# A change to a kernel

A Trainium2 kernel in Tile for eight cores. Each change is traced through the code before it is run; then its result is given, and at the end why.

## The inputs

From the reference program:

~~~python
kernel_name = 'mk_seq_preln_d1_jaxref_r4_4f9719'
~~~

The reference program's inputs, by name, type and shape, before any split over the cores:

~~~text
L0_attn_x: bfloat16 [8, 512, 256]
L0_attn_Wq: bfloat16 [256, 256]
L0_attn_bq: bfloat16 [256]
L0_attn_Wk: bfloat16 [256, 256]
L0_attn_bk: bfloat16 [256]
L0_attn_Wv: bfloat16 [256, 256]
L0_attn_bv: bfloat16 [256]
L0_attn_Wo: bfloat16 [256, 256]
L0_attn_bo: bfloat16 [256]
L0_ffn_gate_w: bfloat16 [16, 256]
L0_ffn_Wg: bfloat16 [16, 1024, 256]
L0_ffn_Wu: bfloat16 [16, 1024, 256]
L0_ffn_Wd: bfloat16 [16, 256, 1024]
L0_ffn_Sg: bfloat16 [512, 256]
L0_ffn_Su: bfloat16 [512, 256]
L0_ffn_Sd: bfloat16 [256, 512]
~~~

## The kernel

This version passes the check below.

~~~python
import numpy as np
import ml_dtypes
from concourse import mybir
import concourse.bass as bass
AF = mybir.ActivationFunctionType
ALU = mybir.AluOpType
AX = mybir.AxisListType
BF = mybir.dt.bfloat16
F32 = mybir.dt.float32
I32 = mybir.dt.int32
ALL = ("core_a", "core_b", "hbm")
RG = [list(range(8))]
NEG = -1.0e30
ROW = 144
T_SEARCH = 16
PASSES = 4
def input_shard_spec():
    return {
        "L0_attn_x": (ALL, None, None),
        "L0_ffn_Wg": (ALL, None, None),
        "L0_ffn_Wu": (ALL, None, None),
        "L0_ffn_Wd": (ALL, None, None),
    }
def _const_tables():
    p = np.arange(128)[:, None]
    cols, off = {"A": [], "B": [], "C": []}, {}
    def put(tb, name, a):
        off[name] = (tb, sum(c.shape[1] for c in cols[tb]), a.shape[1])
        cols[tb].append(a.astype(np.float32))
    put("A", "ident", (p == np.arange(128)[None]).astype(np.float32))
    put("A", "bm", (p // 16 == np.arange(8)[None]).astype(np.float32))
    put("A", "bm4", ((p % 64) // 16 == np.arange(4)[None]).astype(np.float32))
    put("A", "e0", np.repeat((p == 0), 16, 1).astype(np.float32))
    put("A", "ones", np.ones((128, 128)))
    c = np.arange(130)[None]
    r = p % 64
    band = np.where(c < 65, (c == 0) | (c - 1 >= r), (c == 65) | (c - 66 <= r))
    for name in ("mid", "0", "3"):
        hs = []
        for half in range(2):
            ok = band
            if name == "0":
                ok = ok & ~((c == 0) & ((half == 0) | (r == 0)))
                if half == 0:
                    ok = ok & ~((c > 0) & (c < 65))
            if name == "3" and half == 1:
                ok = ok & ~(c > 65)
            hs.append(np.where(ok, 0, NEG))
        put("B", "ms_" + name, np.concatenate(hs, 1))
    vb = np.zeros((128, 272))
    for i in range(16):
        vb[i, i * 17:(i + 1) * 17] = 1
    put("B", "vbm", vb)
    put("C", "tri", (p < np.arange(128)[None]).astype(np.float32))
    put("C", "pcol", p.astype(np.float32))
    put("C", "iv", np.repeat(np.arange(32), 32)[None].repeat(128, 0))
    put("C", "iu", np.repeat(np.arange(16), 32)[None].repeat(128, 0))
    put("C", "jj", np.arange(32)[None].repeat(128, 0))
    return {k: np.concatenate(v, 1).astype(ml_dtypes.bfloat16) for k, v in cols.items()}, off
def kernel(tc, ins, outs):
    nc = tc.nc
    V, S, G, PE = nc.vector, nc.scalar, nc.gpsimd, nc.tensor
    ET = mybir.EngineType
    x_in = ins["L0_attn_x"]
    out = outs[0]
    tabs, off = _const_tables()
    ctab = {k: nc.inline_tensor(v, name="ctab" + k) for k, v in tabs.items()}
    fio = np.zeros((128, 2 * T_SEARCH), np.float32)
    fio[:] = np.tile(np.arange(T_SEARCH), 2)[None]
    ftab = nc.inline_tensor(fio, name="ftab")
    em = np.zeros((8, 128, 2, 16), np.float32)
    for c in range(8):
        for e in range(2):
            em[c, :, e, 2 * c + e] = 1.0
    etab = nc.inline_tensor(em.reshape(8, 128, 32), name="etab")
    pid = nc.sync.partition_id()
    from contextlib import ExitStack
    with ExitStack() as st:
        sb = st.enter_context(tc.tile_pool(name="sb", bufs=1))
        wk = st.enter_context(tc.tile_pool(name="wk", bufs=2))
        ps = st.enter_context(tc.tile_pool(name="ps", bufs=1, space=bass.MemoryType.PSUM))
        dr = st.enter_context(tc.tile_pool(name="dr", bufs=1, space=bass.MemoryType.DRAM))
        def T(shape, dt, name):
            return sb.tile(shape, dt, name=name)
        def psS(dt=F32):
            return ps.tile([128, 512 if dt == F32 else 1024], dt, name="psS", tag="S", bufs=5)
        def psX(dt=F32):
            return ps.tile([128, 512 if dt == F32 else 1024], dt, name="psX", tag="mx", bufs=2)
        def psO(dt=F32):
            return ps.tile([128, 512 if dt == F32 else 1024], dt, name="psO", tag="O", bufs=1)
        def psM(dt=F32):
            flip[0] ^= 1
            return psX(dt) if flip[0] else psO(dt)
        flip = [0]
        S.preload_act_table_set("natural_log_exp_and_others")
        xt = T([128, 4, 256], BF, "xt")
        W = {n: T([128, 2, 256], BF, n) for n in ("Wq", "Wk", "Wv", "Wo")}
        cts = {k: T([128, v.shape[1]], BF, "ct" + k) for k, v in tabs.items()}
        bqc = T([128, 2], BF, "bqc")
        brow = T([1, 2, 256], BF, "brow")
        gw = T([16, 256], BF, "gw")
        ft = T([128, 2 * T_SEARCH], F32, "ft")
        emask = T([128, 2, 16], F32, "emask")
        def ldw(eng, n):
            eng.dma_start(out=W[n][:], in_=ins["L0_attn_" + n].rearrange("(k p) d -> p k d", p=128))
        nc.sync.dma_start(out=xt[:], in_=x_in[0].rearrange("(t p) d -> p t d", p=128))
        S.dma_start(out=cts["A"][:], in_=ctab["A"][:])
        ldw(nc.sync, "Wk")
        ldw(S, "Wq")
        nc.sync.dma_start(out=bqc[:], in_=ins["L0_attn_bq"][:].rearrange("(g p) -> p g", p=128))
        ldw(nc.sync, "Wv")
        S.dma_start(out=cts["B"][:], in_=ctab["B"][:])
        for i, n in enumerate(("bv", "bo")):
            nc.sync.dma_start(out=brow[:, i, :], in_=ins["L0_attn_" + n][:].unsqueeze(0))
        ldw(nc.sync, "Wo")
        nc.sync.dma_start(out=gw[:], in_=ins["L0_ffn_gate_w"][:])
        nc.sync.dma_start(out=ft[:], in_=ftab[:])
        nc.sync.dma_start(out=emask[:].rearrange("p a b -> p (a b)"), in_=etab[bass.ds(pid, 1)].rearrange("o p c -> (o p) c"))
        def C(name, rows=128):
            tb, o, n = off[name]
            return cts[tb][0:rows, o:o + n]
        ident, ones = C("ident"), C("ones")
        iof = ft[:, 0:2 * T_SEARCH]
        SgT = T([128, 2, 512], BF, "SgT")
        SuT = T([128, 2, 512], BF, "SuT")
        SdT = T([128, 4, 256], BF, "SdT")
        WgT = [T([128, 2, 1024], BF, f"WgT{e}") for e in range(2)]
        WuT = [T([128, 2, 1024], BF, f"WuT{e}") for e in range(2)]
        WdT = [T([128, 8, 256], BF, f"WdT{e}") for e in range(2)]
        ctr = [dr.tile([8, 4, 128, 256], BF, name=f"ctr{e}") for e in range(2)]
        ctr_flat = [c[:].rearrange("r t p d -> (r t p d)").rearrange("(a p f) -> a p f", p=128, f=2048) for c in ctr]
        zz = T([128, 2048], BF, "zz")
        late = [(SgT, ins["L0_ffn_Sg"][:]), (SuT, ins["L0_ffn_Su"][:]), (SdT, ins["L0_ffn_Sd"][:])]
        for e in range(2):
            late += [(WgT[e], ins["L0_ffn_Wg"][e]), (WuT[e], ins["L0_ffn_Wu"][e]), (WdT[e], ins["L0_ffn_Wd"][e])]
        def late_dma(n):
            for _ in range(n):
                if late:
                    a, b = late.pop(0)
                    nc.sync.dma_start_transpose(out=a[:], in_=b)
        def late_zero(a):
            nc.sync.dma_start(out=ctr_flat[a // 4][a % 4], in_=zz[:])
        KT = T([128, 2, 512], BF, "KT")
        KM = T([128, 2, 4, 640], BF, "KM")
        eps = T([128, 1], F32, "eps")
        Q016 = T([128, 48], BF, "Q016")
        Va = T([128, 4, 272], BF, "Va")
        Vs = T([128, 5, 272], BF, "Vs")
        VR = T([128, 2, 4, 16, 17], BF, "VR")
        cb = T([128, 6], F32, "cb")
        V.memset(eps[:], 1e-5)
        G.tensor_copy(cb[:, 2:6], C("bm4"))
        G.tensor_scalar(cb[:, 0:2], bqc[:], 0.25, None, op0=ALU.mult)
        G.memset(KM[:, :, :, 0:64], 0.0); G.memset(KM[:, :, :, 576:640], 0.0)
        G.memset(Q016[:], 0.0)
        G.memset(VR[:], 0.0)
        G.memset(zz[:], 0.0)
        G.memset(Va[:].rearrange("p t (h d) -> p t h d", d=17)[:, :, :, 16:17], 1.0)
        G.memset(Vs[0:64, 0, :], 0.0); G.memset(Vs[64:128, 4, :], 0.0)
        man = st.enter_context(ExitStack())
        man.enter_context(tc.manual_schedule(engines={ET.PE, ET.Activation, ET.DVE, ET.SP}))
        late_dma(6)
        wz = T([128, 512], BF, "wz")
        V.memset(wz[:], 0.0)
        pw_ = psX()
        for _ in range(12):
            PE.matmul(pw_[:], lhsT=wz[:, 0:128], rhs=wz[:], start=True, stop=True)
        def layernorm_stats(src, mv, t, pfx):
            s6 = wk.tile([128, 6], F32, name=pfx + "s6")
            V.bn_stats(s6[:], src)
            V.bn_aggr(mv[:, t, :], s6[:])
        def rstd_of(mv, rstd, sl):
            l = wk.tile([128, 4], F32, name="lnv")
            S.activation(l[:, sl], mv[:, sl, 1], AF.Ln, bias=eps[:])
            S.activation(rstd[:, sl], l[:, sl], AF.Exp, scale=-0.5)
        mv1, rs1 = T([128, 4, 2], F32, "mv1"), T([128, 4], F32, "rs1")
        xn = T([128, 4, 256], BF, "xn")
        for t in range(4):
            layernorm_stats(xt[:, t, :], mv1, t, "a")
            rstd_of(mv1, rs1, slice(t, t + 1))
        for t in range(4):
            V.tensor_scalar(xn[:, t, :], xt[:, t, :], mv1[:, t, 0:1], rs1[:, t:t + 1], op0=ALU.subtract, op1=ALU.mult)
        xnT = T([128, 2, 512], BF, "xnT")
        pt = psM(BF)
        for t in range(4):
            for k in range(2):
                PE.transpose(pt[:, k * 512 + t * 128:k * 512 + t * 128 + 128], xn[:, t, k * 128:(k + 1) * 128], ident)
        V.tensor_copy(xnT[:].rearrange("p k t -> p (k t)"), pt[:])
        QT = T([128, 2, 512], BF, "QT")
        orow = C("ones", 1)
        def qk(g):
            pq = [psS(), psS()]
            for which, n in enumerate(("Wk", "Wq")):
                for k in range(2):
                    PE.matmul(pq[which][:], lhsT=W[n][:, k, g * 128:(g + 1) * 128], rhs=xnT[:, k, :], start=(k == 0), stop=(k == 1))
            S.activation(KT[:, g, :], pq[0][:], AF.Copy)
            S.activation(QT[:, g, :], pq[1][:], AF.Identity, scale=0.25, bias=cb[:, g:g + 1])
        def kmask(g, r0):
            for r in range(r0, r0 + 2):
                V.tensor_scalar(KM[:, g, r, 64:576], KT[:, g, :], cb[:, 2 + r:3 + r], None, op0=ALU.mult)
        va4, vs4 = Va[:].rearrange("p t (h d) -> p t h d", d=17), Vs[:].rearrange("p t (h d) -> p t h d", d=17)
        def vproj(tp):
            pv = psS().rearrange("p (i c) -> p i c", c=256)
            for ti in range(2):
                t = 2 * tp + ti
                for k in range(2):
                    PE.matmul(pv[:, ti, :], lhsT=xnT[:, k, t * 128:(t + 1) * 128], rhs=W["Wv"][:, k, :], start=(k == 0), stop=False)
                PE.matmul(pv[:, ti, :], lhsT=orow, rhs=brow[:, 0, :], start=False, stop=True)
            S.activation(va4[:, 2 * tp:2 * tp + 2, :, 0:16], pv.rearrange("p t (h d) -> p t h d", d=16), AF.Copy)
        def vshift():
            nc.sync.dma_start(out=Vs[0:64, 1:5, :], in_=Va[64:128, 0:4, :])
            nc.sync.dma_start(out=Vs[64:128, 0:4, :], in_=Va[0:64, 0:4, :])
            G.tensor_copy(VR[0:64, 1, 0:3, 0::2], va4[0:64, 1:4, 0::2])
            G.tensor_copy(VR[64:128, 0, 1:4, 1::2], va4[64:128, 0:3, 1::2])
            G.tensor_copy(VR[0:64, 0, :, 0::2], vs4[0:64, 1:5, 0::2])
            G.tensor_copy(VR[64:128, 1, :, 1::2], vs4[64:128, 0:4, 1::2])
        bm = C("bm")
        V0 = T([16, 272], BF, "V0")
        m0, l0, rl0 = T([16, 1], F32, "m0"), T([16, 1], F32, "l0"), T([16, 1], F32, "rl0")
        P0 = T([16, 512], BF, "P0")
        P0T = T([128, 64], BF, "P0T")
        T0 = T([16, 272], BF, "T0")
        row0 = T([1, 272], BF, "row0")
        gwT = T([128, 2, 16], BF, "gwT")
        sgw = T([128, 16], F32, "sgw")
        def pre_v0():
            pv0 = psX()
            PE.matmul(pv0[0:16, 0:272], lhsT=C("e0"), rhs=Va[:, 0], start=True, stop=True)
            V.tensor_tensor(V0[:], pv0[0:16, 0:272], C("vbm", 16), op=ALU.mult)
        def pre_a():
            V.tensor_tensor(Q016[:].rearrange("p (g x) -> p g x", x=24)[:, :, 0:8], QT[:, :, 0:1].to_broadcast([128, 2, 8]), bm.unsqueeze(1).to_broadcast([128, 2, 8]), op=ALU.mult)
        def pre_b():
            p = psX()
            for g in range(2):
                PE.matmul(p[0:16, :], lhsT=Q016[:, g * 16:(g + 1) * 16], rhs=KT[:, g, :], start=(g == 0), stop=(g == 1))
            V.tensor_reduce(m0[:], p[0:16, :], axis=AX.X, op=ALU.max, negate=True)
            S.activation(P0[:], p[0:16, :], AF.Exp, bias=m0[:], accum_out=l0[:])
            V.reciprocal(rl0[:], l0[:])
        def pre_c():
            p = psX(BF)
            for kb in range(4):
                PE.transpose(p[:, kb * 16:(kb + 1) * 16], P0[:, kb * 128:(kb + 1) * 128], ident[0:16, 0:16])
            V.tensor_copy(P0T[:], p[:, 0:64])
        def pre_d():
            p = psX()
            for kb in range(4):
                PE.matmul(p[0:16, 0:272], lhsT=P0T[:, kb * 16:(kb + 1) * 16], rhs=Va[:, kb], start=(kb == 0), stop=(kb == 3))
            V.scalar_tensor_tensor(T0[:], p[0:16, 0:272], rl0[:], C("vbm", 16), op0=ALU.mult, op1=ALU.mult)
        def pre_e():
            p = psX()
            PE.matmul(p[0:1, 0:272], lhsT=ones[0:16, 0:1], rhs=T0[:], start=True, stop=True)
            V.tensor_copy(row0[:], p[0:1, 0:272])
        def pre_gw():
            pgw = psX(BF)
            for k in range(2):
                PE.transpose(pgw[:, 16 * k:16 * k + 16], gw[:, k * 128:(k + 1) * 128], ident[0:16, 0:16])
            V.tensor_copy(gwT[:].rearrange("p k e -> p (k e)"), pgw[:, 0:32])
        def pre_sgw():
            p = psX()
            for k in range(2):
                PE.matmul(p[:, 0:16], lhsT=ones, rhs=gwT[:, k, :], start=(k == 0), stop=(k == 1))
            V.tensor_copy(sgw[:], p[:, 0:16])
        Sp, nms, sgs, ls, PTs, Os, pgTs = {}, {}, {}, {}, {}, {}, {}
        def s_chunk(c):
            b, q4 = c // 4, c % 4
            G8, j0 = q4 // 2, 2 * (q4 % 2)
            if q4 == 0:
                nms[b] = wk.tile([128, 16], F32, name="nm")
                sgs[b] = wk.tile([128, 16], F32, name="sg")
            mk = C("ms_0" if b == 0 else ("ms_3" if b == 3 else "ms_mid")).rearrange("p (h a c) -> p h a c", h=2, c=65)
            p = [psS(), psS()]
            Sp[c] = p
            for hf in range(2):
                for i in range(2):
                    PE.matmul(p[i][64 * hf:64 * hf + 64, :].rearrange("p (j a c) -> p j a c", j=2, c=128)[:, :, :, 0:65],
                              lhsT=ident[64 * i:64 * i + 64, 64 * i:64 * i + 64], rhs=mk[64 * i:64 * i + 64, hf].unsqueeze(1).to_broadcast([64, 2, 2, 65]),
                              start=True, stop=False, skip_group_check=True, tile_position=(64 * i, 64 * hf))
            for j in range(2):
                for hf in range(2):
                    for i in range(2):
                        k0 = 128 * b + 64 * hf
                        PE.matmul(p[i][64 * hf:64 * hf + 64, j * 256 + 1:j * 256 + 193],
                                  lhsT=QT[64 * i:64 * i + 64, G8, k0:k0 + 64], rhs=KM[64 * i:64 * i + 64, G8, j0 + j, k0:k0 + 192],
                                  start=False, stop=True, skip_group_check=True, tile_position=(64 * i, 64 * hf))
            for i in range(2):
                PE.matmul(p[i][:, 0:512:256], lhsT=QT[64 * i:64 * i + 64, G8, 128 * b:128 * b + 128], rhs=KM[64 * i:64 * i + 64, G8, j0:j0 + 2, 64],
                          start=False, stop=True, skip_group_check=True, tile_position=(64 * i, 0))
            nm, sg = [t[b][:, 8 * G8:8 * G8 + 8].rearrange("p (i x) -> p i x", x=4)[:, :, j0:j0 + 2] for t in (nms, sgs)]
            for i in range(2):
                V.tensor_reduce(nm[:, i], p[i][:].rearrange("p (j c) -> p j c", c=256)[:, :, 0:193], axis=AX.X, op=ALU.max, negate=True)
                V.tensor_tensor(sg[:, i], p[i][:, 0:512:256], nm[:, i], op=ALU.add)
        def e_chunk(c):
            b, q4 = c // 4, c % 4
            P = wk.tile([128, 768], BF, name="P", bufs=3)
            for rr in range(4):
                i, j = rr // 2, rr % 2
                h = 8 * (q4 // 2) + 2 * (q4 % 2) + 4 * i + j
                S.activation(P[:, rr * 192:(rr + 1) * 192], Sp[c][i][:, j * 256 + 1:j * 256 + 193], AF.Exp, bias=nms[b][:, h:h + 1])
            PT = wk.tile([128, 6, 128], BF, name="PT", bufs=4)
            PTs[c] = PT
            if c < 14:
                nc.sync.dma_start_transpose(out=PT[:], in_=P[:])
            else:
                Pl[c] = P
            if q4 == 3:
                pgb = wk.tile([128, 16], BF, name="pgb")
                S.activation(pgb[:], sgs[b][:], AF.Exp)
                pgTs[b] = pgb
        def p_tr(c):
            p = [psS(BF), psS(BF)]
            for i in range(6):
                PE.transpose(p[i // 3][:, (i % 3) * 128:(i % 3 + 1) * 128], Pl[c][:, i * 128:(i + 1) * 128], ident)
            V.tensor_copy(PTs[c][:, 0:3, :].rearrange("p a q -> p (a q)"), p[0][:, 0:384])
            if c == 14:
                V.tensor_copy(PTs[c][:, 3:6, :].rearrange("p a q -> p (a q)"), p[1][:, 0:384])
            else:
                S.activation(PTs[c][:, 3:6, :].rearrange("p a q -> p (a q)"), p[1][:, 0:384], AF.Copy)
        Pl = {}
        def pg_fin(b):
            p = psX(BF)
            PE.transpose(p[0:16, 0:128], pgTs[b][:], ident)
            t = wk.tile([16, 128], BF, name="pgT")
            V.tensor_copy(t[:], p[0:16, 0:128])
            pgTs[b] = t
        def pv_chunk(c):
            b, q4 = c // 4, c % 4
            PT = PTs[c]
            if q4 == 0:
                Os[b] = psO()
            O = Os[b]
            for pr in range(2):
                he = 8 * (q4 // 2) + 2 * (q4 % 2) + 4 * pr
                ho = he + 1
                ce, co = slice(he * 17, he * 17 + 17), slice(ho * 17, ho * 17 + 17)
                for hf in range(2):
                    vt = Vs[:, b] if hf == 0 else Va[:, b]
                    PE.matmul(O[64 * hf:64 * hf + 64, ce], lhsT=PT[:, 3 * pr, 64 * hf:64 * hf + 64], rhs=vt[:, ce], start=(q4 == 0 and pr == 0), stop=True, skip_group_check=True, tile_position=(0, 64 * hf))
                for hf in range(2):
                    vt = Va[:, b] if hf == 0 else Vs[:, b + 1]
                    PE.matmul(O[64 * hf:64 * hf + 64, co], lhsT=PT[:, 3 * pr + 2, 64 * hf:64 * hf + 64], rhs=vt[:, co], start=False, stop=True, skip_group_check=True, tile_position=(0, 64 * hf))
                for hf in range(2):
                    PE.matmul(O[64 * hf:64 * hf + 64, he * 17:he * 17 + 34], lhsT=PT[:, 3 * pr + 1, 64 * hf:64 * hf + 64], rhs=VR[:, hf, b, he:he + 2].rearrange("p h d -> p (h d)"), start=False, stop=True, skip_group_check=True, tile_position=(0, 64 * hf))
            if q4 == 3:
                PE.matmul(O[:, 0:272], lhsT=pgTs[b][:], rhs=V0[:], start=False, stop=True, skip_group_check=True)
        x1 = T([128, 4, 256], F32, "x1")
        mv2, rs2 = T([128, 4, 2], F32, "mv2"), T([128, 4], F32, "rs2")
        xr = T([128, 4, ROW], F32, "xr")
        xn2T = T([128, 2, 512], BF, "xn2T")
        sc = T([128, 4, 16], F32, "sc")
        scs = T([128, 8, 4, 2], F32, "scs")
        ons, ots, los = {}, {}, {}
        def tail0(b):
            On = wk.tile([128, 256], BF, name="On")
            O3 = Os[b][:, 0:272].rearrange("p (h d) -> p h d", d=17)
            rec = wk.tile([128, 16, 1], F32, name="rec")
            V.reciprocal(rec[:], O3[:, :, 16:17])
            V.tensor_tensor(On[:].rearrange("p (h d) -> p h d", d=16), O3[:, :, 0:16], rec[:].to_broadcast([128, 16, 16]), op=ALU.mult)
            if b == 0:
                V.tensor_copy(On[0:1, :].rearrange("p (h d) -> p h d", d=16), row0[:].rearrange("p (h d) -> p h d", d=17)[:, :, 0:16])
            ons[b] = On
        def tail1(b):
            pT = psX(BF)
            for k in range(2):
                PE.transpose(pT[:, k * 128:(k + 1) * 128], ons[b][:, k * 128:(k + 1) * 128], ident)
            OT = wk.tile([128, 2, 128], BF, name="OT")
            cp(b, OT[:].rearrange("p k q -> p (k q)"), pT[:, 0:256])
            ots[b] = OT
        def cp(b, o, i):
            if b < 2:
                V.tensor_copy(o, i)
            else:
                S.activation(o, i, AF.Copy)
        def tail2(b):
            pw = psX()
            PE.matmul(pw[:, 0:256], lhsT=orow, rhs=brow[:, 1, :], start=True, stop=False)
            for k in range(2):
                PE.matmul(pw[:, 0:256], lhsT=ots[b][:, k, :], rhs=W["Wo"][:, k, :], start=False, stop=(k == 1))
            V.tensor_tensor(x1[:, b, :], xt[:, b, :], pw[:, 0:256], op=ALU.add)
            xhi = wk.tile([128, 256], BF, name="xhi")
            xlo = wk.tile([128, 256], BF, name="xlo")
            (S.activation(xhi[:], x1[:, b, :], AF.Copy) if b >= 2 else G.tensor_copy(xhi[:], x1[:, b, :]))
            s6 = wk.tile([128, 6], F32, name="bs6")
            V.bn_stats(s6[:], x1[:, b, :])
            E = V if b >= 2 else G
            E.tensor_tensor(xlo[:], x1[:, b, :], xhi[:], op=ALU.subtract)
            V.bn_aggr(mv2[:, b, :], s6[:])
            rstd_of(mv2, rs2, slice(b, b + 1))
            los[b] = (xhi, xlo)
        def tail3(b):
            px = psX(BF)
            for i, t in enumerate(los[b]):
                for k in range(2):
                    PE.transpose(px[:, 256 * i + k * 128:256 * i + (k + 1) * 128], t[:, k * 128:(k + 1) * 128], ident)
            xT = wk.tile([128, 2, 2, 128], BF, name="xT")
            V.tensor_copy(xT[:].rearrange("p a k q -> p (a k q)"), px[:, 0:512])
            los[b] = xT
        def tail4(b):
            pl = psX()
            for a in range(2):
                for k in range(2):
                    PE.matmul(pl[:, 0:16], lhsT=los[b][:, a, k, :], rhs=gwT[:, k, :], start=(a == 0 and k == 0), stop=(a == 1 and k == 1))
            u = wk.tile([128, 16], F32, name="u")
            V.scalar_tensor_tensor(u[:], sgw[:], mv2[:, b, 0:1], pl[:, 0:16], op0=ALU.mult, op1=ALU.subtract)
            lm, nr = wk.tile([128, 1], F32, name="lm"), wk.tile([128, 1], F32, name="nr")
            V.tensor_scalar(nr[:], rs2[:, b:b + 1], -1.0, None, op0=ALU.mult)
            V.tensor_reduce(lm[:], u[:], axis=AX.X, op=ALU.min)
            V.tensor_tensor(lm[:], lm[:], rs2[:, b:b + 1], op=ALU.mult)
            ex = wk.tile([128, 16], F32, name="ex")
            es = wk.tile([128, 1], F32, name="es")
            S.activation(ex[:], u[:], AF.Exp, bias=lm[:], scale=nr[:], accum_out=es[:])
            er = wk.tile([128, 1], F32, name="er")
            V.reciprocal(er[:], es[:])
            V.tensor_scalar(scs[:, :, b, :], ex[:].rearrange("p (s e) -> p s e", e=2), er[:], None, op0=ALU.mult)
            G.tensor_scalar(xr[:, b, 128:144], ex[:], er[:], None, op0=ALU.mult)
        def tail5(b):
            E = V if b >= 2 else G
            E.tensor_scalar(xr[:, b, 0:128].bitcast(BF), x1[:, b, :], mv2[:, b, 0:1], rs2[:, b:b + 1], op0=ALU.subtract, op1=ALU.mult)
        def tail6(b):
            px = psX(BF)
            for k in range(2):
                PE.transpose(px[:, k * 128:(k + 1) * 128], xr[:, b, k * 64:(k + 1) * 64].bitcast(BF), ident)
            cp(b, xn2T[:, :, 128 * b:128 * b + 128], px[:, 0:256].rearrange("p (k q) -> p k q", q=128))
        PVL = 4
        sched = {}
        def at(step, f, *a):
            sched.setdefault(step, []).append((f, a))
        at(0, kmask, 0, 2)
        at(0, qk, 1)
        at(1, kmask, 1, 0)
        at(1, vproj, 0)
        at(1, vproj, 1)
        at(1, vshift)
        at(1, kmask, 1, 2)
        for i, f in enumerate((pre_a, pre_v0, pre_b, pre_c, pre_d, pre_e, pre_gw, pre_sgw)):
            at(max(2, i + 1), f)
        for i in range(3):
            at(4 + 3 * i, late_dma, 1)
        tl = (tail0, tail1, tail2, tail3, tail4, tail5, tail6)
        for b in range(3):
            at(4 * b + 6, pg_fin, b)
            for i, f in enumerate(tl):
                at(4 * b + 3 + PVL + i + (i > 3 and b == 0), f, b)
        drain = [(e_chunk, 15), (tail5, 1), (tail1, 2), (tail6, 1), (p_tr, 14), (pv_chunk, 12), (tail2, 2), (p_tr, 15), (pv_chunk, 13), (tail3, 2), (pv_chunk, 14), (pg_fin, 3),
                 (tail4, 2), (pv_chunk, 15), (tail0, 3), (tail1, 3), (tail2, 3), (tail5, 2), (tail3, 3), (tail4, 3), (tail6, 2), (tail5, 3), (tail6, 3)]
        qk(0)
        kmask(0, 0)
        for s in range(16):
            todo = [x for x in sched.get(s, []) if not (x[0].__name__.startswith("tail") and x[1][0] == 2 and x[0] is not tail0)]
            old = [x for x in todo if x[0] in (tail4, tail5, tail6)]
            new_ = [x for x in todo if x[0] in (tail0, tail1, tail2, tail3)]
            for f, a in old:
                f(*a)
            s_chunk(s)
            if 0 <= s - 1:
                e_chunk(s - 1)
            for f, a in todo:
                if (f, a) not in old and (f, a) not in new_:
                    f(*a)
            if 0 <= s - PVL:
                pv_chunk(s - PVL)
            for f, a in new_:
                f(*a)
        for f, a in drain:
            f(a)
        nc.sync.dma_start(out=cts["C"][:], in_=ctab["C"][:])
        for i in range(8):
            late_zero(i)
        def xchg(o, i, sems_kind, pat, **kw):
            with tc.collective(replica_groups=RG, shared_outs=[o], sems=1) as cc:
                (recv,) = cc.sems
                inc = cc.remote_dma_broadcast_einops(o, i, remote_sem=recv, **{sems_kind: pat}, **kw)
                cc.wait_inc(recv, inc, acquire=[o])
        scr = T([128, 8, 8], F32, "scr")
        xchg(scr[:], scs[:].rearrange("p s t e -> p s (t e)"), "rearrange", "R p S k -> S p R k")
        xg = dr.tile([8, 4, 128, ROW], F32, name="xg")
        xchg(xg[:], xr[:], "repeat", "R p t d -> S R t p d")
        base = T([128, 4, 256], F32, "base")
        hs = T([128, 4, 512], BF, "hs")
        gas, uss = {}, {}
        def sh_g(m):
            p = psS()
            for k in range(2):
                PE.matmul(p[:], lhsT=SgT[:, k, m * 128:(m + 1) * 128], rhs=xn2T[:, k, :], start=(k == 0), stop=(k == 1))
            gas[m] = wk.tile([128, 512], BF, name="gas")
            S.activation(gas[m][:], p[:], AF.Gelu)
        def sh_u(m):
            p = psS()
            for k in range(2):
                PE.matmul(p[:], lhsT=SuT[:, k, m * 128:(m + 1) * 128], rhs=xn2T[:, k, :], start=(k == 0), stop=(k == 1))
            u_ = wk.tile([128, 512], BF, name="uss")
            S.activation(u_[:], p[:], AF.Copy)
            G.tensor_tensor(hs[:, m, :], gas[m][:], u_[:], op=ALU.mult)
        def sh_dn():
            for t in range(4):
                p = psM()
                for m in range(4):
                    PE.matmul(p[:, 0:256], lhsT=hs[:, m, t * 128:(t + 1) * 128], rhs=SdT[:, m, :], start=(m == 0), stop=(m == 3))
                V.tensor_tensor(base[:, t, :], x1[:, t, :], p[:, 0:256], op=ALU.add)
        sh_g(0)
        sh_u(0)
        sh_plan = [[(sh_g, 1)], [(sh_u, 1)], [(sh_g, 2)], [(sh_u, 2)]]
        s2 = T([128, 2, 32], F32, "s2")
        V.tensor_copy(s2[:].rearrange("p e (r t) -> p e r t", t=4), scr[:].rearrange("p r (t e) -> p e r t", e=2))
        pcf = T([128, 1], F32, "pcf")
        V.tensor_copy(pcf[:], C("pcol"))
        Ts = T_SEARCH
        thr = wk.tile([128, 2, Ts], F32, name="thr")
        V.tensor_scalar(thr[:], iof.rearrange("p (e k) -> p e k", e=2), 1.0 / Ts, None, op0=ALU.mult)
        lo = T([128, 2, 1], F32, "lo")
        for ps_i in range(PASSES):
            pc = psM()
            for hh in range(2):
                cmp = wk.tile([128, 16, 2, Ts], BF, name="cmp")
                V.tensor_tensor(cmp[:], s2[:, :, 16 * hh:16 * hh + 16].rearrange("p e j -> p j e").unsqueeze(3).to_broadcast([128, 16, 2, Ts]), thr[:].unsqueeze(1).to_broadcast([128, 16, 2, Ts]), op=ALU.is_ge)
                for j in range(16):
                    PE.matmul(pc[:, 0:2 * Ts], lhsT=ones, rhs=cmp[:, j].rearrange("p e k -> p (e k)"), start=(hh == 0 and j == 0), stop=(hh == 1 and j == 15))
            for f, m in sh_plan[ps_i]:
                f(m)
            ge = wk.tile([128, 2, Ts], F32, name="ge")
            V.scalar_tensor_tensor(ge[:], pc[:, 0:2 * Ts].rearrange("p (e k) -> p e k", e=2), 512.0, thr[:], op0=ALU.is_ge, op1=ALU.mult)
            V.tensor_reduce(lo[:].rearrange("p e o -> p (e o)"), ge[:], axis=AX.X, op=ALU.max)
            if ps_i < PASSES - 1:
                thr = wk.tile([128, 2, Ts], F32, name="thr")
                V.scalar_tensor_tensor(thr[:], iof.rearrange("p (e k) -> p e k", e=2), float(Ts) ** -(ps_i + 2), lo[:].to_broadcast([128, 2, Ts]), op0=ALU.mult, op1=ALU.add)
        mk = T([128, 2, 32], BF, "mk")
        V.tensor_tensor(mk[:], s2[:], lo[:].to_broadcast([128, 2, 32]), op=ALU.is_ge)
        pp = psM()
        mkf = mk[:].rearrange("p e j -> p (e j)")
        PE.matmul(pp[:, 64:128], lhsT=ones, rhs=mkf, start=True, stop=True, skip_group_check=True)
        PE.matmul(pp[:, 0:64], lhsT=C("tri"), rhs=mkf, start=True, stop=True, skip_group_check=True)
        sh_g(3)
        sh_u(3)
        big = T([128, 64], F32, "big")
        V.tensor_scalar(big[:], mkf, -4096.0, 4096.0, op0=ALU.mult, op1=ALU.add)
        cnt = T([128, 2, 32], F32, "cnt")
        V.tensor_copy(cnt[:].rearrange("p e j -> p (e j)"), pp[:, 64:128])
        inc = T([128, 2, 32], F32, "inc")
        for e in range(2):
            V.tensor_tensor_scan(inc[:, e, :], cnt[:, e, :], cnt[:, e, :], 0.0, op0=ALU.add, op1=ALU.bypass)
        V.tensor_tensor(big[:], big[:], pp[:, 0:64], op=ALU.add)
        V.tensor_tensor(inc[:], inc[:], cnt[:], op=ALU.subtract)
        posi = T([128, 64], I32, "posi")
        V.tensor_tensor(posi[:], inc[:].rearrange("p e j -> p (e j)"), big[:], op=ALU.add)
        vi, ui = T([128, 64], I32, "vi"), T([128, 64], I32, "ui")
        V.tensor_scalar(vi[:], posi[:], 31, None, op0=ALU.bitwise_and)
        V.tensor_scalar(ui[:], posi[:], 5, None, op0=ALU.logical_shift_right)
        vb, ub = T([128, 2, 32], BF, "vb"), T([128, 2, 32], BF, "ub")
        V.tensor_copy(vb[:].rearrange("p e j -> p (e j)"), vi[:])
        V.tensor_copy(ub[:].rearrange("p e j -> p (e j)"), ui[:])
        idx = [T([128, 4], I32, f"idx{e}") for e in range(2)]
        xgf = xg[:].rearrange("r t p d -> (r t p) d")
        ctf = [c[:].rearrange("r t p d -> (r t p) d") for c in ctr]
        xe = [T([128, 4, ROW], F32, f"xe{e}") for e in range(2)]
        for e in range(2):
            V1 = T([128, 32, 32], BF, f"V1{e}")
            V.tensor_tensor(V1[:], vb[:, e].unsqueeze(1).to_broadcast([128, 32, 32]), C("iv").rearrange("p (v j) -> p v j", j=32), op=ALU.is_equal)
            U1 = T([128, 2, 16, 32], BF, f"U1{e}")
            V.tensor_tensor(U1[:, 0], ub[:, e].unsqueeze(1).to_broadcast([128, 16, 32]), C("iu").rearrange("p (v j) -> p v j", j=32), op=ALU.is_equal)
            V.tensor_tensor(U1[:, 1], U1[:, 0], C("jj").unsqueeze(1).to_broadcast([128, 16, 32]), op=ALU.mult)
            V.tensor_scalar(U1[:, 0], U1[:, 0], pcf[:], None, op0=ALU.mult)
            pid_ps = psM()
            for j in range(32):
                PE.matmul(pid_ps[0:32, 0:32], lhsT=V1[:, :, j], rhs=U1[:, :, :, j].rearrange("p w u -> p (w u)"), start=(j == 0), stop=(j == 31))
            idxf = T([32, 16], F32, f"idxf{e}")
            V.tensor_copy(idxf[:], pid_ps[0:32, 0:16])
            V.scalar_tensor_tensor(idxf[:], pid_ps[0:32, 16:32], 128.0, idxf[:], op0=ALU.mult, op1=ALU.add)
            for q in range(4):
                V.tensor_copy(idx[e][32 * q:32 * q + 32, :], idxf[:, q::4])
            for h in range(4):
                G.indirect_dma_start(out=xe[e][:, h, :], out_offset=None, in_=xgf, in_offset=bass.IndirectOffsetOnAxis(ap=idx[e][:, h:h + 1], axis=0))
        sh_dn()
        ws, hTs = {}, {}
        scat = {}
        def gu(e, a):
            if a == 0:
                hTs[e] = T([128, 8, 512], BF, f"hT{e}")
                ws[e] = T([128, 4], F32, f"w{e}")
            xeT = wk.tile([128, 2, 256], BF, name="xeT")
            pt = psM(BF)
            for h in range(2):
                for k in range(2):
                    PE.transpose(pt[:, k * 256 + h * 128:k * 256 + h * 128 + 128], xe[e][:, 2 * a + h, k * 64:(k + 1) * 64].bitcast(BF), ident)
            V.tensor_copy(xeT[:].rearrange("p k t -> p (k t)"), pt[:, 0:512])
            wsl = wk.tile([128, 2, 16], F32, name="wsl")
            V.tensor_tensor(wsl[:], xe[e][:, 2 * a:2 * a + 2, 128:144], emask[:, e:e + 1, :].to_broadcast([128, 2, 16]), op=ALU.mult)
            V.tensor_reduce(ws[e][:, 2 * a:2 * a + 2], wsl[:], axis=AX.X, op=ALU.add)
            for m in range(8):
                p = psS()
                for i, w_ in enumerate((WgT[e], WuT[e])):
                    for k in range(2):
                        PE.matmul(p[:, i * 256:(i + 1) * 256], lhsT=w_[:, k, m * 128:(m + 1) * 128], rhs=xeT[:, k, :], start=(k == 0), stop=(k == 1))
                ga = wk.tile([128, 256], BF, name="ga", bufs=3)
                S.activation(ga[:], p[:, 0:256], AF.Gelu)
                V.tensor_tensor(hTs[e][:, m, a * 256:(a + 1) * 256], ga[:], p[:, 256:512], op=ALU.mult)
        def dn(e, a):
            for h in (2 * a, 2 * a + 1):
                p = psM()
                for m in range(8):
                    PE.matmul(p[:, 0:256], lhsT=hTs[e][:, m, h * 128:(h + 1) * 128], rhs=WdT[e][:, m, :], start=(m == 0), stop=(m == 7))
                eo = wk.tile([128, 256], BF, name="eo", bufs=4)
                V.tensor_scalar(eo[:], p[:, 0:256], ws[e][:, h:h + 1], None, op0=ALU.mult)
                d = G.indirect_dma_start(out=ctf[e], out_offset=bass.IndirectOffsetOnAxis(ap=idx[e][:, h:h + 1], axis=0), in_=eo[:], in_offset=None)
                for o in scat.setdefault(e, []):
                    tc.declare_no_dep(d.ins, o, reason="the slots of one expert hold different tokens")
                scat[e].append(d.ins)
        cr = [T([128, 8, 4, 256], BF, f"cr{e}") for e in range(2)]
        fin = T([128, 4, 256], BF, "fin")
        fo = T([128, 8, 4, 256], BF, "fo")
        gu(0, 0)
        gu(0, 1)
        dn(0, 0)
        dn(0, 1)
        gu(1, 0)
        xchg(cr[0][:], ctr[0][:], "rearrange", "R S t p d -> S p R t d")
        gu(1, 1)
        dn(1, 0)
        dn(1, 1)
        acc = [psS(), psS()]
        def add(e, t):
            for r in range(8):
                PE.matmul(acc[t // 2][:, (t % 2) * 256:(t % 2) * 256 + 256], lhsT=ident, rhs=cr[e][:, r, t, :], start=(e == 0 and r == 0 and t % 2 == 0), stop=True, skip_group_check=True)
        for t in range(4):
            add(0, t)
        outv = out[:].rearrange("b (t p) d -> p b t d", p=128)
        with tc.collective(replica_groups=RG, shared_outs=[cr[1][:]], sems=4) as cc:
            incs = [cc.remote_dma_broadcast_einops(cr[1][:, :, t, :], ctr[1][:, t], remote_sem=cc.sems[t], rearrange="R S p d -> S p R d") for t in range(4)]
            for t in range(4):
                cc.wait_inc(cc.sems[t], incs[t], acquire=[cr[1][:, :, t, :]])
        for t in range(4):
            add(1, t)
            V.tensor_tensor(fin[:, t, :], base[:, t, :], acc[t // 2][:, (t % 2) * 256:(t % 2) * 256 + 256], op=ALU.add)
        with tc.collective(replica_groups=RG, shared_outs=[fo[:]], sems=4) as cc:
            incs = [cc.remote_dma_broadcast_einops(fo[:, :, t, :], fin[:, t, :], remote_sem=cc.sems[t], repeat="R p d -> S p R d") for t in range(4)]
            for t in range(4):
                cc.wait_inc(cc.sems[t], incs[t], acquire=[fo[:, :, t, :]])
        for t in range(4):
            nc.sync.dma_start(out=outv[:, :, t, :], in_=fo[:, :, t, :])
        man.close()
~~~

## The check

Each version is built for the chip and then run in the instruction-level simulator with its race detector on. The run must end, and the outputs must be finite and agree with the reference within bounds. A version can fail by a data race, a semaphore race, a deadlock, NaN or inf, wrong values, a read of memory that it has not written, or a refusal by the build. The simulator fills memory that was never written with NaN and refuses most reads of bytes that still belong to an earlier tile. Tile gives a tile its slot at its first write; tiles of one tag take their slots in the order in which the code first writes them, while other ready work may be reordered; a deadlock over slots is found when the kernel is built.

## Change 1, to the kernel above

~~~diff
--- before.py
+++ after.py
@@ -98,6 +98,7 @@
         cts = {k: T([128, v.shape[1]], BF, "ct" + k) for k, v in tabs.items()}
         bqc = T([128, 2], BF, "bqc")
         brow = T([1, 2, 256], BF, "brow")
+        boc = T([128, 2], BF, "boc")
         gw = T([16, 256], BF, "gw")
         ft = T([128, 2 * T_SEARCH], F32, "ft")
         emask = T([128, 2, 16], F32, "emask")
@@ -114,6 +115,7 @@
             nc.sync.dma_start(out=brow[:, i, :], in_=ins["L0_attn_" + n][:].unsqueeze(0))
         ldw(nc.sync, "Wo")
         nc.sync.dma_start(out=gw[:], in_=ins["L0_ffn_gate_w"][:])
+        nc.sync.dma_start(out=boc[:], in_=ins["L0_attn_bo"][:].rearrange("(g p) -> p g", p=128))
         nc.sync.dma_start(out=ft[:], in_=ftab[:])
         nc.sync.dma_start(out=emask[:].rearrange("p a b -> p (a b)"), in_=etab[bass.ds(pid, 1)].rearrange("o p c -> (o p) c"))
         def C(name, rows=128):
@@ -197,7 +199,7 @@
             S.activation(QT[:, g, :], pq[1][:], AF.Identity, scale=0.25, bias=cb[:, g:g + 1])
         def kmask(g, r0):
             for r in range(r0, r0 + 2):
-                V.tensor_scalar(KM[:, g, r, 64:576], KT[:, g, :], cb[:, 2 + r:3 + r], None, op0=ALU.mult)
+                (G if (g, r0) == (1, 2) else V).tensor_scalar(KM[:, g, r, 64:576], KT[:, g, :], cb[:, 2 + r:3 + r], None, op0=ALU.mult)
         va4, vs4 = Va[:].rearrange("p t (h d) -> p t h d", d=17), Vs[:].rearrange("p t (h d) -> p t h d", d=17)
         def vproj(tp):
             pv = psS().rearrange("p (i c) -> p i c", c=256)
@@ -260,6 +262,28 @@
             for k in range(2):
                 PE.matmul(p[:, 0:16], lhsT=ones, rhs=gwT[:, k, :], start=(k == 0), stop=(k == 1))
             V.tensor_copy(sgw[:], p[:, 0:16])
+        WoT = T([128, 2, 256], BF, "WoT")
+        WG = T([128, 2, 2, 16], BF, "WG")
+        xtT = T([128, 4, 2, 128], BF, "xtT")
+        def pre_wot():
+            p = psX(BF)
+            for dk in range(2):
+                for k in range(2):
+                    PE.transpose(p[:, dk * 256 + k * 128:dk * 256 + (k + 1) * 128], W["Wo"][:, k, dk * 128:(dk + 1) * 128], ident)
+            S.activation(WoT[:].rearrange("p a b -> p (a b)"), p[:, 0:512], AF.Copy)
+        def pre_wg():
+            p = psX()
+            for k in range(2):
+                for dk in range(2):
+                    PE.matmul(p[:, 16 * k:16 * k + 16], lhsT=WoT[:, dk, k * 128:(k + 1) * 128], rhs=gwT[:, dk, :], start=(dk == 0), stop=(dk == 1))
+            pk = p[:, 0:32].rearrange("p (k e) -> p k e", e=16)
+            V.tensor_copy(WG[:, 0], pk)
+            V.tensor_tensor(WG[:, 1], pk, WG[:, 0], op=ALU.subtract)
+        def pre_xt(b):
+            p = psX(BF)
+            for k in range(2):
+                PE.transpose(p[:, k * 128:(k + 1) * 128], xt[:, b, k * 128:(k + 1) * 128], ident)
+            S.activation(xtT[:, b].rearrange("p k q -> p (k q)"), p[:, 0:256], AF.Copy)
         Sp, nms, sgs, ls, PTs, Os, pgTs = {}, {}, {}, {}, {}, {}, {}
         def s_chunk(c):
             b, q4 = c // 4, c % 4
@@ -348,7 +372,7 @@
         xn2T = T([128, 2, 512], BF, "xn2T")
         sc = T([128, 4, 16], F32, "sc")
         scs = T([128, 8, 4, 2], F32, "scs")
-        ons, ots, los = {}, {}, {}
+        ons, ots, pls = {}, {}, {}
         def tail0(b):
             On = wk.tile([128, 256], BF, name="On")
             O3 = Os[b][:, 0:272].rearrange("p (h d) -> p h d", d=17)
@@ -363,48 +387,36 @@
             for k in range(2):
                 PE.transpose(pT[:, k * 128:(k + 1) * 128], ons[b][:, k * 128:(k + 1) * 128], ident)
             OT = wk.tile([128, 2, 128], BF, name="OT")
-            cp(b, OT[:].rearrange("p k q -> p (k q)"), pT[:, 0:256])
+            cp(OT[:].rearrange("p k q -> p (k q)"), pT[:, 0:256])
             ots[b] = OT
-        def cp(b, o, i):
-            if b < 2:
-                V.tensor_copy(o, i)
-            else:
-                S.activation(o, i, AF.Copy)
+        def cp(o, i):
+            S.activation(o, i, AF.Copy)
         def tail2(b):
+            pl = psS() if b == 3 else psX()
+            pls[b] = pl
+            for k in range(2):
+                PE.matmul(pl[:, 0:16], lhsT=xtT[:, b, k, :], rhs=gwT[:, k, :], start=(k == 0), stop=False)
+                PE.matmul(pl[:, 0:16], lhsT=boc[:, k:k + 1].to_broadcast([128, 128]), rhs=gwT[:, k, :], start=False, stop=False)
             pw = psX()
-            PE.matmul(pw[:, 0:256], lhsT=orow, rhs=brow[:, 1, :], start=True, stop=False)
+            PE.matmul(pw[:, 0:256], lhsT=ident, rhs=xt[:, b, :], start=True, stop=False)
+            PE.matmul(pw[:, 0:256], lhsT=orow, rhs=brow[:, 1, :], start=False, stop=False)
             for k in range(2):
                 PE.matmul(pw[:, 0:256], lhsT=ots[b][:, k, :], rhs=W["Wo"][:, k, :], start=False, stop=(k == 1))
-            V.tensor_tensor(x1[:, b, :], xt[:, b, :], pw[:, 0:256], op=ALU.add)
-            xhi = wk.tile([128, 256], BF, name="xhi")
-            xlo = wk.tile([128, 256], BF, name="xlo")
-            (S.activation(xhi[:], x1[:, b, :], AF.Copy) if b >= 2 else G.tensor_copy(xhi[:], x1[:, b, :]))
+            for a in range(2):
+                for k in range(2):
+                    PE.matmul(pl[:, 0:16], lhsT=ots[b][:, k, :], rhs=WG[:, a, k, :], start=False, stop=(a == 1 and k == 1))
             s6 = wk.tile([128, 6], F32, name="bs6")
-            V.bn_stats(s6[:], x1[:, b, :])
-            E = V if b >= 2 else G
-            E.tensor_tensor(xlo[:], x1[:, b, :], xhi[:], op=ALU.subtract)
+            V.bn_stats(s6[:], pw[:, 0:256])
             V.bn_aggr(mv2[:, b, :], s6[:])
             rstd_of(mv2, rs2, slice(b, b + 1))
-            los[b] = (xhi, xlo)
-        def tail3(b):
-            px = psX(BF)
-            for i, t in enumerate(los[b]):
-                for k in range(2):
-                    PE.transpose(px[:, 256 * i + k * 128:256 * i + (k + 1) * 128], t[:, k * 128:(k + 1) * 128], ident)
-            xT = wk.tile([128, 2, 2, 128], BF, name="xT")
-            V.tensor_copy(xT[:].rearrange("p a k q -> p (a k q)"), px[:, 0:512])
-            los[b] = xT
+            S.activation(x1[:, b, :], pw[:, 0:256], AF.Copy)
         def tail4(b):
-            pl = psX()
-            for a in range(2):
-                for k in range(2):
-                    PE.matmul(pl[:, 0:16], lhsT=los[b][:, a, k, :], rhs=gwT[:, k, :], start=(a == 0 and k == 0), stop=(a == 1 and k == 1))
             u = wk.tile([128, 16], F32, name="u")
-            V.scalar_tensor_tensor(u[:], sgw[:], mv2[:, b, 0:1], pl[:, 0:16], op0=ALU.mult, op1=ALU.subtract)
+            V.scalar_tensor_tensor(u[:], sgw[:], mv2[:, b, 0:1], pls[b][:, 0:16], op0=ALU.mult, op1=ALU.subtract)
             lm, nr = wk.tile([128, 1], F32, name="lm"), wk.tile([128, 1], F32, name="nr")
-            V.tensor_scalar(nr[:], rs2[:, b:b + 1], -1.0, None, op0=ALU.mult)
             V.tensor_reduce(lm[:], u[:], axis=AX.X, op=ALU.min)
             V.tensor_tensor(lm[:], lm[:], rs2[:, b:b + 1], op=ALU.mult)
+            V.tensor_scalar(nr[:], rs2[:, b:b + 1], -1.0, None, op0=ALU.mult)
             ex = wk.tile([128, 16], F32, name="ex")
             es = wk.tile([128, 1], F32, name="es")
             S.activation(ex[:], u[:], AF.Exp, bias=lm[:], scale=nr[:], accum_out=es[:])
@@ -419,7 +431,7 @@
             px = psX(BF)
             for k in range(2):
                 PE.transpose(px[:, k * 128:(k + 1) * 128], xr[:, b, k * 64:(k + 1) * 64].bitcast(BF), ident)
-            cp(b, xn2T[:, :, 128 * b:128 * b + 128], px[:, 0:256].rearrange("p (k q) -> p k q", q=128))
+            cp(xn2T[:, :, 128 * b:128 * b + 128], px[:, 0:256].rearrange("p (k q) -> p k q", q=128))
         PVL = 4
         sched = {}
         def at(step, f, *a):
@@ -433,21 +445,25 @@
         at(1, kmask, 1, 2)
         for i, f in enumerate((pre_a, pre_v0, pre_b, pre_c, pre_d, pre_e, pre_gw, pre_sgw)):
             at(max(2, i + 1), f)
+        at(7, pre_wot)
+        at(8, pre_wg)
+        for b in range(4):
+            at((5, 6, 9, 10)[b], pre_xt, b)
         for i in range(3):
             at(4 + 3 * i, late_dma, 1)
-        tl = (tail0, tail1, tail2, tail3, tail4, tail5, tail6)
+        tl = (tail0, tail1, tail2, tail4, tail5, tail6)
         for b in range(3):
             at(4 * b + 6, pg_fin, b)
             for i, f in enumerate(tl):
-                at(4 * b + 3 + PVL + i + (i > 3 and b == 0), f, b)
-        drain = [(e_chunk, 15), (tail5, 1), (tail1, 2), (tail6, 1), (p_tr, 14), (pv_chunk, 12), (tail2, 2), (p_tr, 15), (pv_chunk, 13), (tail3, 2), (pv_chunk, 14), (pg_fin, 3),
-                 (tail4, 2), (pv_chunk, 15), (tail0, 3), (tail1, 3), (tail2, 3), (tail5, 2), (tail3, 3), (tail4, 3), (tail6, 2), (tail5, 3), (tail6, 3)]
+                at(4 * b + 3 + PVL + i + (i > 1 and b == 0), f, b)
+        drain = [(e_chunk, 15), (tail1, 2), (tail6, 1), (p_tr, 14), (pv_chunk, 12), (tail2, 2), (p_tr, 15), (pv_chunk, 13), (tail4, 2), (pv_chunk, 14), (pg_fin, 3),
+                 (pv_chunk, 15), (tail0, 3), (tail1, 3), (tail5, 2), (tail2, 3), (tail6, 2), (tail4, 3), (tail5, 3), (tail6, 3)]
         qk(0)
         kmask(0, 0)
         for s in range(16):
             todo = [x for x in sched.get(s, []) if not (x[0].__name__.startswith("tail") and x[1][0] == 2 and x[0] is not tail0)]
-            old = [x for x in todo if x[0] in (tail4, tail5, tail6)]
-            new_ = [x for x in todo if x[0] in (tail0, tail1, tail2, tail3)]
+            old = [x for x in todo if x[0] in (tail5, tail6)]
+            new_ = [x for x in todo if x[0] in (tail0, tail1, tail2, tail4)]
             for f, a in old:
                 f(*a)
             s_chunk(s)
@@ -471,9 +487,12 @@
                 inc = cc.remote_dma_broadcast_einops(o, i, remote_sem=recv, **{sems_kind: pat}, **kw)
                 cc.wait_inc(recv, inc, acquire=[o])
         scr = T([128, 8, 8], F32, "scr")
-        xchg(scr[:], scs[:].rearrange("p s t e -> p s (t e)"), "rearrange", "R p S k -> S p R k")
         xg = dr.tile([8, 4, 128, ROW], F32, name="xg")
-        xchg(xg[:], xr[:], "repeat", "R p t d -> S R t p d")
+        xc = ExitStack()
+        cc = xc.enter_context(tc.collective(replica_groups=RG, shared_outs=[scr[:], xg[:]], sems=2))
+        inc_s = cc.remote_dma_broadcast_einops(scr[:], scs[:].rearrange("p s t e -> p s (t e)"), remote_sem=cc.sems[0], rearrange="R p S k -> S p R k")
+        inc_x = cc.remote_dma_broadcast_einops(xg[:], xr[:], remote_sem=cc.sems[1], repeat="R p t d -> S R t p d")
+        cc.wait_inc(cc.sems[0], inc_s, acquire=[scr[:]])
         base = T([128, 4, 256], F32, "base")
         hs = T([128, 4, 512], BF, "hs")
         gas, uss = {}, {}
@@ -489,7 +508,7 @@
                 PE.matmul(p[:], lhsT=SuT[:, k, m * 128:(m + 1) * 128], rhs=xn2T[:, k, :], start=(k == 0), stop=(k == 1))
             u_ = wk.tile([128, 512], BF, name="uss")
             S.activation(u_[:], p[:], AF.Copy)
-            G.tensor_tensor(hs[:, m, :], gas[m][:], u_[:], op=ALU.mult)
+            V.tensor_tensor(hs[:, m, :], gas[m][:], u_[:], op=ALU.mult)
         def sh_dn():
             for t in range(4):
                 p = psM()
@@ -548,6 +567,8 @@
         V.tensor_copy(vb[:].rearrange("p e j -> p (e j)"), vi[:])
         V.tensor_copy(ub[:].rearrange("p e j -> p (e j)"), ui[:])
         idx = [T([128, 4], I32, f"idx{e}") for e in range(2)]
+        cc.wait_inc(cc.sems[1], inc_x, acquire=[xg[:]])
+        xc.close()
         xgf = xg[:].rearrange("r t p d -> (r t p) d")
         ctf = [c[:].rearrange("r t p d -> (r t p) d") for c in ctr]
         xe = [T([128, 4, ROW], F32, f"xe{e}") for e in range(2)]
~~~

### Trace

1. The diff in order.
- New `boc` [128,2] BF, loaded by a sync DMA from `bo`.
- `kmask(1,2)` moves from V to G.
- New `WoT`, `WG`, `xtT`, with `pre_wot`, `pre_wg`, `pre_xt` on tag `mx` (2 slots).
- `cp` always on S.
- `tail2` gains `pl` (tag `mx`, or `S` for b=3) and residual matmuls into `pw`; `xhi`/`xlo` and `tail3` go.
- `tail4` reads `pls[b]`.
- New steps, drain and old/new split.
- Two exchanges become one collective with two semaphores, closed before the gathers.
- `sh_u` multiply goes from G to V.

2. `boc`. The pattern `"(g p) -> p g"` puts bo[128g+p] at [p,g], the same two-chunk layout as `gwT[:, k, :]`. The DMA writes it before any tail. As stationary operand, `boc[:, k:k+1].to_broadcast([128, 128])` has column step 0. Is that legal? It is a [128,128] BF operand in SBUF whose partition step comes from dim 0; the Trainium skill's TensorE page gives fast weight load a column step from -1,023 to 1,024, and 0 lies inside.

3. `kmask(1,2)` on G writes KM[:,1,2:4,64:576] from KT[:,1] and `cb`, all SBUF, so Pool's lack of PSUM does not matter. The first reader is `s_chunk(3)` (G8=1, j0=2) at step 3; the write is emitted at step 1, and Tile tracks this RAW. Pool's earlier VR copies wait for `Va` and the shift DMAs, none of which wait for KM[:,1,2:4].

4. Who writes the new names first? The sched list at step 7 holds `pre_gw` (i=6) before `pre_wot`; step 8 holds `pre_sgw`, then `pre_wg`. `pre_xt` runs at 5, 6, 9, 10. `tail2(0)` is at 7+2+1=10 and is in `new_`, so it follows `pre_xt(3)` of the same step. Thus gwT, WG, xtT[0] and boc all precede it. xtT[1] (step 6) precedes `tail2(1)` (13); xtT[2] and xtT[3] precede the drain.

5. Algebra. `pre_wot` places the transpose of Wo[k-block rows, dk-block columns] at columns dk*256+k*128, so WoT[d,dk,k*128+m] = Wo[k*128+m, dk*128+d]. `pre_wg` then gives sum over dk of WoT.T @ gwT, which is (Wo gate^T) for row block k. The groups k=0 and k=1 share a bank, but group 0 is finished before group 1's start clears bits, and nothing accumulates into it later. WG[:,0] is the BF rounding and WG[:,1] its residual. One PSUM input and one SBUF input: legal.

6. Logits: `pl` = xt·gw + bo·gw + On·(WGhi+WGlo). x1 = xt + bo + On·Wo, so pl = x1·gw. xt, bo, gw and On are the BF values themselves; only the Wo·gw product is split, as x1 was split earlier. Does this lose enough to move a threshold? A two-term BF split keeps roughly 16 bits, like the old xhi/xlo. `pw` starts with ident.T @ xt, exact, and adds the bias and Wo terms; `S.activation(x1...)` copies the full residual stream. No double addition of xt remains, because the V add was removed.

7. Flags: pl starts at k=0 only; the other seven matmuls have start False. pw is another tile, hence another bank, so its start leaves pl's bits alone.

8. Slots of `mx`, the main suspicion: pl stays live from `tail2` until `tail4`'s u, so only one slot rotates in between.
- b=0: step 10 pl and pw; step 11 has no other mx user before `tail4(0)`, which comes first in `new_`, before `tail0(1)`.
- b=1: step 13 `tail6(0)` is old and finishes its px on S earlier; then pl, pw. Step 14 runs `pg_fin(2)` before `tail4(1)`. pg_fin's p needs a slot: pl holds one; pw's is freed by bn_stats and the S copy to x1, both earlier in program order and independent of pg_fin. Its V copy then proceeds, and `tail4(1)` follows. With slots taken from a free pool as Tile does, this has no cycle. A strict rotation onto pl's slot would deadlock, as the V copy precedes u; the allocator description is a free pool, so this closes.
- b=2: drain `tail2(2)`, `p_tr(15)` (tag S), `pv_chunk(13)`, `tail4(2)`: no mx use between.
- b=3: pl is on tag S; px of `tail6(2)` reuses pw's mx slot.

9. Tag S in the drain: e_chunk(15) is first, freeing the last Sp pair; p_tr(14) and p_tr(15) take two each and V/S copies free them. pl(3) takes one of five, released by `tail4(3)`, before `sh_g(0)` asks.

10. Schedule coverage. b=1: tails at 11, 12, 13, 14, 15, 16; `tail5(1)` runs at step 15, and step 16 is outside the loop, with `(tail6, 1)` in the drain. `tail5(1)` left the drain and is not lost. b=2: only `tail0` at 15; the drain holds 1, 2, 4, 5, 6. b=3: all six in the drain. `tail5(2)` precedes `tail6(2)`. pv_chunk(12) claims O after `tail0(2)` at step 15.

11. Engine order in `tail2`: V bn_stats, bn_aggr; S Ln, Exp, then copy of pw. V and S both read the pw bank; could they collide? Tile's bank tracker serializes two engines on a bank. `tail4`'s u has SBUF sgw and PSUM pl, one PSUM tensor input. `bn_stats` on 256 columns of PSUM is a plain VectorE read.

12. Collective: `scr` and `xg` have separate semaphores, so neither wait can be met by the other's increments. scr is acquired before the `s2` copy; `cc.wait_inc(cc.sems[1], inc_x, acquire=[xg[:]])` precedes the indirect gathers. Between them the only former G work, the sh_u multiply, is now on V, so no Pool compute sits behind the pending wait. Sources `scs` and `xr` are complete in program order after the drain. The later cr[1] collective already posts several sends and then waits per semaphore. Compute emitted inside an open collective is new; what its entry and exit emit is not printed, so no fault can be based on it.

13. `sh_u` on V: gas and u_ are SBUF BF written by S earlier; V waits only on S, whose PSUM input comes from PE matmuls already issued. The compare passes on V come after in order, and PE's pc matmuls for a pass precede that pass's sh call, so no circular wait appears.

14. Space: added 4+1024+128+2048 B; removed xhi/xlo 2×2×512 and xT 2×1024, 4096 B. Usage falls.

15. Weighing: the values agree algebraically, every new name is written first, and semaphores are split. The riskiest new access is the long-lived pl on a two-slot tag, at step 14; pw's earlier release by bn_stats and the x1 copy closes it. The remaining doubt is the open collective around unrelated work. The forecast is a pass.

Verdict before the run: it passes the check (chance of passing: 77 in 100).

### Result

The version passed the check.

## Why change 1 passed

A near version read memory that it had not written, or went out of bounds:

~~~text
concourse.bass_interp.WorkerFailure: Worker process crashed during simulation: 1 (exit code 1), 2 (exit code 1), 3 (exit code 1), 4 (exit code 1), 5 (exit code 1), 6 (exit code 1), 7 (exit code 1), 8 (exit code 1)
Worker 1 raised RuntimeError: Attempt to read data for sbuf tensor xn2T_250 (id: 69) accessed memory that's partially uninitialized
(The other workers' errors are in this exception's `raised`, and on stderr.)
~~~

From that version to this one:

~~~diff
--- before.py
+++ after.py
@@ -457,5 +457,5 @@
             for i, f in enumerate(tl):
                 at(4 * b + 3 + PVL + i + (i > 1 and b == 0), f, b)
-        drain = [(e_chunk, 15), (tail1, 2), (p_tr, 14), (pv_chunk, 12), (tail2, 2), (p_tr, 15), (pv_chunk, 13), (tail4, 2), (pv_chunk, 14), (pg_fin, 3),
+        drain = [(e_chunk, 15), (tail1, 2), (tail6, 1), (p_tr, 14), (pv_chunk, 12), (tail2, 2), (p_tr, 15), (pv_chunk, 13), (tail4, 2), (pv_chunk, 14), (pg_fin, 3),
                  (pv_chunk, 15), (tail0, 3), (tail1, 3), (tail5, 2), (tail2, 3), (tail6, 2), (tail4, 3), (tail5, 3), (tail6, 3)]
         qk(0)
~~~

It could most easily have broken where the tails are spread over steps. `at(4 * b + 3 + PVL + i + (i > 1 and b == 0), f, b)` puts the six tails of b=1 at steps 11 to 16, but `for s in range(16)` ends at 15. So `tail6(1)` (i=5, step 16) is never taken from `sched`, and only the drain entry `(tail6, 1)` emits it. `tail5(1)` lands on 15 and may leave the drain.

`tail6(b)` is the only writer of `xn2T[:, :, 128 * b:128 * b + 128]`, and `sh_g`/`sh_u` read `xn2T[:, k, :]`, all 512 columns. The near version's drain lacked `(tail6, 1)`, the one differing entry. Columns 128 to 255 stayed unwritten, and the message names `xn2T_250` as "partially uninitialized"; the reading instruction is not named, and `sh_g(0)` is the likely first. In this version b=0 writes at step 13 and b=1, 2 and 3 in the drain.

The rule, that every byte `sh_g` and `sh_u` read must have been written, comes from the checker and its message. The near version was not run on a chip.

The trace in hindsight. Step 10 decided it: "step 16 is outside the loop, with `(tail6, 1)` in the drain". Step 13 is false in "The compare passes on V come after in order": that holds for `sh_u(0)`; `sh_u(1)` follows the compares of passes 0 and 1, and `sh_u(2)` and `sh_u(3)` follow all four. Step 12's "no Pool compute sits behind the pending wait" rests on a false premise: `wait_inc` here executes nothing and holds no engine; this core's later reads and writes of the buffer in `acquire=`, here `xg`, wait for the count. Step 8's free-pool closing leans on an allocator detail, and "px of `tail6(2)` reuses pw's mx slot" is a guess, since the other slot may serve. The pass settles the build doubt over slots and the compute inside the open collective.

To carry over. When a change renumbers a step schedule with a fixed loop end, list for each block which calls fall past the last step and check that the drain emits each one before its output is read whole.
